# A change to a kernel

A Trainium2 kernel in Tile. Each change is traced through the code before it is run; then its result is given, and at the end why.

## The inputs

From the reference program:

~~~python
kernel_name = 'mk_gnn_preln_d1_gnn_r8_e49cb8'
_drawn_inputs = setup_inputs
def setup_inputs(seed: int=0):
    np.random.seed(seed)
    _w = jnp.asarray
    def _rec_inputs():
        import jax
        import jax.numpy as jnp
        _gk = jax.random.key(seed)
        x = -0.0003713 + 1 * jax.random.normal(jax.random.fold_in(_gk, 1), (6250, 256), jnp.float32)
        src = jax.random.randint(jax.random.fold_in(_gk, 2), (100000,), 0, 6250, jnp.int32)
        dst = jax.random.randint(jax.random.fold_in(_gk, 3), (100000,), 0, 6250, jnp.int32)
        _o = jnp.argsort(dst, stable=True)
        src = src[_o]
        dst = dst[_o]
        return (x, src, dst)
    x, src, dst = _rec_inputs()
    def _L0_gnn_setup():
        import jax, jax.numpy as jnp
        import numpy as np
        N = 6250
        E = 100000
        C = 256
        NOUT = 64
        NL = 4
        def _glorot(key, shape):
            fan_in, fan_out = (shape[-2], shape[-1])
            lim = np.sqrt(6.0 / (fan_in + fan_out)).astype(np.float32)
            return jax.random.uniform(key, shape, jnp.float32, -lim, lim)
        key = jax.random.key(seed)
        ks = jax.random.split(key, 16)
        inp = {'x': jax.random.normal(ks[0], (N, C), jnp.float32), 'src': jax.random.randint(ks[1], (E,), 0, N, jnp.int32), 'dst': jax.random.randint(ks[2], (E,), 0, N, jnp.int32), 'W1s': _glorot(ks[3], (NL - 1, C, C)), 'b1s': jax.random.normal(ks[4], (NL - 1, C), jnp.float32) * 0.01, 'W2s': _glorot(ks[5], (NL - 1, C, C)), 'b2s': jax.random.normal(ks[6], (NL - 1, C), jnp.float32) * 0.01, 'W3s': _glorot(ks[7], (NL - 1, C, C)), 'b3s': jax.random.normal(ks[8], (NL - 1, C), jnp.float32) * 0.01, 'cW1': _glorot(ks[9], (C, C)), 'cb1': jax.random.normal(ks[10], (C,), jnp.float32) * 0.01, 'cW2': _glorot(ks[11], (C, NOUT)), 'cb2': jax.random.normal(ks[12], (NOUT,), jnp.float32) * 0.01, 'cW3': _glorot(ks[13], (NOUT, C)), 'cb3': jax.random.normal(ks[14], (C,), jnp.float32) * 0.01}
        return inp
    _L0_gnn_all = _L0_gnn_setup()
    _L0_gnn_in = {k: v for k, v in _L0_gnn_all.items() if k in ('W1s', 'b1s', 'W2s', 'b2s', 'W3s', 'b3s', 'cW1', 'cb1', 'cW2', 'cb2', 'cW3', 'cb3')}
    del _L0_gnn_all
    return {'x': x, 'src': src, 'dst': dst, 'L0_gnn_W1s': _L0_gnn_in['W1s'], 'L0_gnn_b1s': _L0_gnn_in['b1s'], 'L0_gnn_W2s': _L0_gnn_in['W2s'], 'L0_gnn_b2s': _L0_gnn_in['b2s'], 'L0_gnn_W3s': _L0_gnn_in['W3s'], 'L0_gnn_b3s': _L0_gnn_in['b3s'], 'L0_gnn_cW1': _L0_gnn_in['cW1'], 'L0_gnn_cb1': _L0_gnn_in['cb1'], 'L0_gnn_cW2': _L0_gnn_in['cW2'], 'L0_gnn_cb2': _L0_gnn_in['cb2'], 'L0_gnn_cW3': _L0_gnn_in['cW3'], 'L0_gnn_cb3': _L0_gnn_in['cb3']}
def setup_inputs(seed=0):
    import zlib
    import numpy as np
    out = dict(_drawn_inputs(seed))
    spreads = {}
    factors = {'x': 36.531,
     'L0_gnn_b1s': 64.0,
     'L0_gnn_b2s': 39.015,
     'L0_gnn_b3s': 29.823,
     'L0_gnn_cb1': 200.0,
     'L0_gnn_cb2': 200.0,
     'L0_gnn_cb3': 200.0}
    for name, (base, spread) in spreads.items():
        noise = np.random.default_rng([zlib.crc32(name.encode()), seed]).standard_normal(out[name].shape)
        drawn = base * np.exp(spread * noise) if base else spread * noise
        out[name] = jnp.asarray(drawn.astype(out[name].dtype))
    for name, factor in factors.items():
        out[name] = (out[name] * factor).astype(out[name].dtype)
    return out
~~~

## The kernel

This version passes the check below. Parts that the changes do not touch are left out, as marked.

~~~python
from contextlib import ExitStack
import concourse.bass as bass
import concourse.tile as tile
from concourse import mybir
from concourse.masks import make_identity
from concourse._compat import with_exitstack
F32 = mybir.dt.float32
I32 = mybir.dt.int32
U8 = mybir.dt.uint8
F32R = mybir.dt.float32r
BF16 = mybir.dt.bfloat16
AF = mybir.ActivationFunctionType
OP = mybir.AluOpType
PSUM = bass.MemoryType.PSUM
DRAM = bass.MemoryType.DRAM
P = 128
# ... lines 17 to 36 left out
):
    nc = tc.nc
    N, C = x.shape
    (E,) = src.shape
    NLAYER = W1s.shape[0]
    NOUT = cW2.shape[1]
    EPS = 1e-5
    KC = C // P
    NT = -(-N // P)
    LAST = N - (NT - 1) * P
    EC = -(-E // P)
    NB = NT + 1
    NTILE = (E + NT * (P - 1)) // P
    GR = 16
    NSLOT = -(-(NTILE + 1) // GR) * GR
    AHEAD = 8
    GN = 4
    groups = [(t, min(GN, NT - t)) for t in range(0, NT, GN)]
    const = ctx.enter_context(tc.tile_pool(name="const", bufs=1))
# ... lines 56 to 59 left out
    nc.gpsimd.iota(iota_lo, pattern=[[1, P]], base=0, channel_multiplier=0,
                   allow_small_or_imprecise_dtypes=True)
# ... lines 62 to 69 left out
    slots = dram.tile([P * NSLOT, 1], I32, name="slots")
# ... lines 71 to 91 left out
        for t0, n in groups:
# ... lines 93 to 98 left out
                std = pool.tile([P, 1], F32, name="std")
# ... lines 100 to 107 left out
    with tc.tile_pool(name="prep", bufs=1) as prep, tc.tile_pool(
        name="norm", bufs=2
    ) as norm, tc.tile_pool(
        name="prep_ps", bufs=2, space=PSUM
    ) as pps, tc.tile_pool(name="prep_ps1", bufs=1, space=PSUM) as pps1:
# ... lines 113 to 117 left out
        full, rest = divmod(E, EC)
# ... lines 119 to 133 left out
        hi = prep.tile([P, EC], F32, name="hi")
# ... lines 135 to 145 left out
        nc.gpsimd.iota(before_i, pattern=[[1, P]], base=0, channel_multiplier=-1)
        before = prep.tile([P, P], F32, name="before")
        nc.vector.tensor_scalar(before, before_i, 0.0, None, op0=OP.is_gt)
        iota_t = prep.tile([P, NSLOT], F32, name="iota_t")
        nc.gpsimd.iota(iota_t, pattern=[[1, NSLOT]], base=0, channel_multiplier=0,
                       allow_small_or_imprecise_dtypes=True)
# ... lines 152 to 161 left out
        tiles = prep.tile([P, NB], F32, name="tiles")
        nc.vector.tensor_copy(tiles, tiles_i)
        ends = prep.tile([P, NB], F32, name="ends")
        nc.vector.tensor_tensor_scan(ends, ones_row[:, :NB], tiles, 0.0, op0=OP.mult, op1=OP.add)
        base = prep.tile([P, NB], F32, name="base")
# ... lines 167 to 169 left out
        nc.tensor.matmul(prior, before, cnt, start=True, stop=True)
# ... lines 171 to 180 left out
        first = prep.tile([P, 1], F32, name="first")
        nc.vector.tensor_copy(first[:NB], start_t[:NB])
        begun = prep.tile([P, NSLOT], F32, name="begun")
# ... lines 184 to 197 left out
        slot = prep.tile([P, EC], I32, name="slot")
# ... lines 199 to 201 left out
        nc.vector.tensor_scalar(slot, slot, 7, None, op0=OP.arith_shift_right)
        addr = prep.tile([P, EC], I32, name="addr")
        nc.vector.scalar_tensor_tensor(addr, lane, float(NSLOT), slot, op0=OP.mult, op1=OP.add)
# ... lines 205 to 216 left out
        held = prep.tile([P, NSLOT], I32, name="held")
        ld = nc.sync.dma_start(out=held, in_=slots.rearrange("(p t) one -> p (t one)", p=P))
        for st in scatters:
            tc.add_manual_dep(
                ld.ins, st.name,
                mybir.DependencyInfo(mybir.DependencyClass.Sync, mybir.DependencyReason.DATA),
                reason="the scatters don't wait for each other",
            )
        nc.vector.tensor_scalar(idx, held, 7, None, op0=OP.arith_shift_right)
# ... lines 226 to 228 left out
    wpool = ctx.enter_context(tc.tile_pool(name="weights", bufs=1))
# ... lines 230 to 238 left out
        with nc.allow_non_contiguous_dma(reason="a bias, by partition"):
# ... lines 240 to 246 left out
    layers = []
# ... lines 248 to 257 left out
    work = ctx.enter_context(tc.tile_pool(name="work", bufs=2))
    gath = ctx.enter_context(tc.tile_pool(name="gath", bufs=24))
    hots = ctx.enter_context(tc.tile_pool(name="hots", bufs=AHEAD + 4))
    ps_e = ctx.enter_context(tc.tile_pool(name="ps_e", bufs=3, space=PSUM))
    ps_m = ctx.enter_context(tc.tile_pool(name="ps_m", bufs=5, space=PSUM))
    def aggregate(table):
        rows, hot, at = {}, {}, {}
# ... lines 265 to 272 left out
        with tc.manual_schedule(engines={mybir.EngineType.DVE}):
            for j in range(AHEAD):
                ready(j)
            for j in range(NTILE):
                if j % GR == 0:
                    _, at = nc.values_load_multi_w_load_instructions(
# ... lines 279 to 283 left out
                sums = ps_e.tile([P, C], F32, name="sums")
# ... lines 285 to 287 left out
    def dense(hin, k, w, b, m, width, name):
        mc = -(-m // P)
        mp = min(m, P)
        ht = work.tile([P, KC, GN * P], F32, name=name)
        for i in range(mc):
            ps = ps_m.tile([P, GN * P], F32, name="ps")
# ... lines 294 to 298 left out
    def mlp(weights, mid, table):
        w1, b1, w2, b2, w3, b3 = weights
        for t0, n in groups:
            width = n * P
            ht = work.tile([P, KC, GN * P], F32, name="ht")
            for c in range(KC):
                ps = ps_m.tile([P, GN * P], F32, name="ps")
# ... lines 306 to 309 left out
            h1 = dense(ht, KC, w1, b1, C, width, "h1")
            h2 = dense(h1, KC, w2, b2, mid, width, "h2")
# ... lines 312 to 316 left out
            for i in range(0, n, 2):
                m = min(2, n - i)
                ps = ps_m.tile([P, 2, C], F32, name="ps")
                for q in range(m):
                    cols = slice((i + q) * P, (i + q + 1) * P)
# ... lines 322 to 362 left out
):
    nc = tc.nc
    N, C = x.shape
    (E,) = src.shape
    NLAYER = W1s.shape[0]
    NOUT = cW2.shape[1]
    EPS = 1e-5
    KC = C // P
    NT = -(-N // P)
    LAST = N - (NT - 1) * P
    GD = 4
# ... lines 374 to 379 stand in the diff
    Q = P // 4
    TS = 9
    T = 2 * TS
    CUT = (3, 5)
    ROUNDS = [(3, 3), (4, 4), (0, 5), (1, 6), (2, 7), (None, 8)]
    EB = -(-E // P)
    NEAR = 11 * P
    EC = 892
    FULL = 112
    assert NSUB < P and FULL * EC < E <= FULL * EC + EC + 1
    gone = [(0, 4), (4, 4), (8, 4), (12, 4), (16, 3), (44, 4), (48, 1)]
    panels = [(19, 3), (22, 4), (26, 4), (30, 4), (34, 3), (37, 3), (40, 4), (44, 4)]
# ... lines 392 to 394 left out
    NQ = len(gone)
    PW = 4 * T
    left = [T * sum(n for _, n in gone[:q]) for q in range(NQ + 1)]
    const = ctx.enter_context(tc.tile_pool(name="const", bufs=1))
    dram = ctx.enter_context(tc.tile_pool(name="dram", bufs=1, space=DRAM))
    ps_g = ctx.enter_context(tc.tile_pool(name="ps_g", bufs=1, space=PSUM))
    ps_m = ctx.enter_context(tc.tile_pool(name="ps_m", bufs=2, space=PSUM))
    XY = const.tile([P, NT, 2 * C], F32R, name="XY")
# ... lines 403 to 408 left out
    colf = const.tile([P, P], F32, name="colf")
    cols = const.tile([P, HW], BF16, name="cols")
    lanes = const.tile([P, P], BF16, name="lanes")
# ... lines 412 to 431 left out
    def load_biases(pool):
# ... lines 433 to 442 left out
        def turn():
            ps = ps_m.tile([P, W], F32, name="ps")
# ... lines 445 to 452 left out
    def fused(pool, w3_aps, w1_aps):
# ... lines 454 to 461 left out
        for l in range(NLAYER):
            w3, w1 = loaded[l]
            w3t = pool.tile([P, KC, C], F32, name="w3t", bufs=1)
            for k in range(KC):
                ps = ps_m.tile([P, W], F32, name="ps")
# ... lines 467 to 472 left out
            yield
            w = pool.tile([P, KC + 1, C], F32, name="w31", bufs=1)
            for i in range(KC + 1):
                ps = ps_m.tile([P, W], F32, name="ps")
                for k in range(KC):
                    left = w3t[:, k, i * P:(i + 1) * P] if i < KC else b3b[:, k, :]
                    nc.tensor.matmul(ps[:, :C], left, w1[:, k, :], start=(k == 0),
                                     stop=(k == KC - 1))
                nc.scalar.copy(w[:, i, :], ps[:, :C])
            nc.sync.dma_start(out=w31d[l], in_=w.rearrange("p k c -> p (k c)"))
# ... lines 483 to 492 stand in the diff
            )
    def ask(n):
        for _ in range(min(n, len(asks))):
            to, e, at = asks.pop(0)
# ... lines 497 to 500 left out
            after(got, "edges are asked for a few at a time")
    def look(pool):
        firsts_i = pool.tile([1, EB], I32, name="near_i", bufs=1)
        with nc.allow_non_contiguous_dma(reason="each tile's first destination"):
# ... lines 505 to 514 left out
        low = pool.tile([P, 1], F32, name="low", bufs=1)
        nc.gpsimd.iota(low, pattern=[[0, 1]], base=0, channel_multiplier=64,
                       allow_small_or_imprecise_dtypes=True)
# ... lines 518 to 520 left out
        nc.gpsimd.iota(edge, pattern=[[-GD, GSUB + 1]], base=0, channel_multiplier=0,
                       allow_small_or_imprecise_dtypes=True)
# ... lines 523 to 527 left out
        for h in range(2):
            e0, e1 = h * (EB // 2), EB // 2 if h == 0 else EB
            ps = ps_m.tile([P, W], F32, name="ps")
# ... lines 531 to 534 left out
        at = pool.tile([P, 1], F32, name="at_f", bufs=1)
# ... lines 536 to 540 left out
        near_i = pool.tile([P, NEAR], I32, name="near_i", bufs=1)
        nc.gpsimd.indirect_dma_start(
            out=near_i[:NSUB, :], out_offset=None, in_=dst.rearrange("(o e) -> o e", o=1),
            in_offset=bass.IndirectOffsetOnAxis(ap=at_i[:NSUB, 0:1], axis=1),
        )
        yield
        place_i = pool.tile([P, NQ, PW], I32, name="hi", bufs=1)
        for q, (b, _) in enumerate(gone):
            nc.gpsimd.iota(place_i[:, q, :], pattern=[[1, PW]], base=T * b, channel_multiplier=-TS)
        place = pool.tile([P, 1], F32, name="place", bufs=1)
# ... lines 551 to 563 stand in the diff
                nc.vector.tensor_scalar(junk[:NSUB], near[:NSUB], float(GD * q), None,
                                        op0=OP.is_lt, op1=OP.add, accum_out=less[:NSUB, q:q + 1])
            else:
                nc.scalar.activation(junk2[:NSUB], near[:NSUB], AF.Sign, bias=edge[:NSUB, q:q + 1],
                                     accum_out=less[:NSUB, q:q + 1])
                yield
        nc.vector.tensor_scalar(less[:NSUB, DV:], less[:NSUB, DV:], -0.5, float(NEAR // 2),
                                op0=OP.mult, op1=OP.add)
        first = pool.tile([P, GSUB + 1], F32, name="first", bufs=1)
        nc.vector.tensor_scalar(first[:NSUB], less[:NSUB], at[:NSUB, 0:1], None, op0=OP.add)
        starts = pool.tile([NSUB, GSUB], I32, name="starts", bufs=1)
        nc.vector.tensor_scalar(starts, first[:NSUB, :GSUB], float(E - P), None, op0=OP.min)
        wd = pool.tile([P, GSUB, P], I32, name="wd", bufs=1)
        ws = pool.tile([P, GSUB, P], I32, name="ws", bufs=1)
# ... lines 578 to 582 left out
        sel = pool.tile([P, NQ, PW], F32, name="near_i", bufs=1)
        some = pool.tile([P, NQ, PW], F32, name="rel", bufs=1)
# ... lines 585 to 589 left out
        ps = ps_m.tile([P, W], F32, name="ps")
# ... lines 591 to 598 left out
        for q, (b, _) in enumerate(gone):
# ... lines 600 to 606 left out
        base = pool.tile([P, NQ], F32, name="base", bufs=1)
        nc.vector.tensor_scalar(base[:PW], spread[:PW, :, 1], -1.0, None, op0=OP.add)
        gds = pool.tile([P, 2, NQ, P], I32, name="near_i", bufs=1)
        gd, gs = gds[:, 0], gds[:, 1]
        for q, (_, n) in enumerate(gone):
            for w, e in ((gd, dst), (gs, src)):
                asks.append((w[:n * T, q, :], e, from_i[:n * T, q:q + 1]))
        yield
        H = GSUB // 4
        for q0 in range(0, GSUB, H):
            cut = slice(q0, q0 + H)
            ask(len(asks) - 2 * (GSUB - q0 - H) - 2 * NQ)
# ... lines 619 to 637 stand in the diff
                    for k in range(4):
                        nc.tensor.transpose(ps[:, k * NSUB:(k + 1) * NSUB], t[:NSUB, i + k, :],
                                            ident[:NSUB, :NSUB])
                    nc.scalar.copy(o[:, q0 + i:q0 + i + 4, :],
                                   ps[:, :4 * NSUB].rearrange("p (q s) -> p q s", q=4)[:, :, S0:])
            yield
        ask(len(asks))
        fd = pool.tile([P, NQ, P], F32, name="wd", bufs=1)
        fs = pool.tile([P, NQ, P], F32, name="near", bufs=1)
        for q, (_, n) in enumerate(gone):
            nc.vector.tensor_scalar(fd[:n * T, q, :], gd[:n * T, q, :], base[:n * T, q:q + 1], None,
                                    op0=OP.subtract)
# ... lines 650 to 655 stand in the diff
                nc.tensor.transpose(ps[:, left[q]:left[q + 1]], t[:n * T, q, :],
                                    ident[:n * T, :n * T])
            if o is rel:
                nc.vector.tensor_scalar(o, ps[:, :left[NQ]], -1.0, None, op0=OP.add)
            else:
                nc.vector.tensor_copy(o, ps[:, :left[NQ]])
        yield
# ... lines 663 to 684 left out
        bad = ps_m.tile([P, W], F32, name="ps")
        nc.tensor.matmul(bad[:1, :4], ones[:, 0:1], wrong, start=True, stop=True)
        total = pool.tile([1, 1], F32, name="total", bufs=1)
        nc.vector.tensor_reduce(total, bad[:1, :4], axis=mybir.AxisListType.X, op=OP.add)
        nc.vector.tensor_scalar(good, total, 0.0, None, op0=OP.is_equal)
        yield
    def normed(pool, ps_t, ps_z):
        G = 6
        w1 = load_w("w1_0", W1s[0], pool, nc.scalar, bufs=1)
# ... lines 694 to 700 stand in the diff
            xs[t0] = pool.tile([P, G, C], F32, name="xs", bufs=4)
            if t0 + n == NT and LAST < P:
                nc.gpsimd.memset(xs[t0][:, n - 1, :], 0.0)
            rows_io(x, t0, n, xs[t0], True)
        def moments(s):
            i0, n = pairs[s]
            for i in range(i0, i0 + n):
                stats = pool.tile([P, nc.vector.BN_STATS_DIM], F32, name="stats", bufs=4)
                nc.vector.bn_stats(stats, xs[i // G * G][:, i % G, :])
                nc.vector.bn_aggr(mv[:, i, :], stats)
            if (i0 + n) % G == 0 or i0 + n == NT:
                t0 = (i0 + n - 1) // G * G
# ... lines 713 to 718 stand in the diff
        def scale(s):
            i0, n = pairs[s]
            h[s] = pool.tile([P, 2, C], F32, name="h", bufs=2)
            for i in range(i0, i0 + n):
                nc.scalar.activation(h[s][:, i - i0, :], xs[i // G * G][:, i % G, :], AF.Relu,
                                     bias=shift[:, i:i + 1], scale=rstd[:, i:i + 1])
        def turn(s):
            n = pairs[s][1]
            hs = h.pop(s)
# ... lines 728 to 732 left out
            ht[s] = pool.tile([P, KC, 2 * P], F32, name="ht", bufs=2)
            nc.scalar.copy(ht[s][:, :, :n * P],
                           pt.rearrange("p (c n) -> p c n", c=KC)[:, :, :n * P])
        def times(s):
            n = pairs[s][1]
            t = ht.pop(s)
            zp[s] = ps_z.tile([P, W], F32, name="bp")
            for i in range(n):
                for c in range(KC):
# ... lines 742 to 757 stand in the diff
            rows_io(tables[0], i0, n, zs.pop(s), False)
        for t0 in range(0, 4 * G, G):
            load(t0)
# ... lines 761 to 774 stand in the diff
            name="ps_t", bufs=2, space=PSUM
        ) as ps_t, tc.tile_pool(name="ps_z", bufs=2, space=PSUM) as ps_z:
            looked = look(prep)
# ... lines 778 to 782 left out
            nc.vector.memset(eps, EPS)
            turn_biases, (b1, b2, b3) = load_biases(prep)
            ahead_w = fused(prep, [W3s[l] for l in range(NLAYER)],
# ... lines 786 to 793 stand in the diff
            turn_biases()
            for _ in range(2 * NLAYER):
                next(looked)
                next(ahead_w)
# ... lines 798 to 804 stand in the diff
        work = ctx.enter_context(tc.tile_pool(name="work", bufs=1))
        mat = {}
        weights = {}
        def load_weights(l):
            w2 = load_w("w2", W2s[l] if l < NLAYER else cW2, work, nc.sync)
            if l < NLAYER:
                w3 = work.tile([P, KC + 1, C], F32, name="w3")
                nc.sync.dma_start(out=w3.rearrange("p k c -> p (k c)"), in_=w31d[l])
            else:
                w3 = late.tile([NOUT, C], F32, name="cw3", bufs=1)
                nc.sync.dma_start(out=w3, in_=cW3)
# ... lines 816 to 818 left out
                w3 = (w3, row)
# ... lines 820 to 823 left out
        pairs = {}
        def pair(hots, k):
            if k < len(batches):
                s = batches[k][1]
                pairs[s] = hots.tile([P, 2, GSUB, 2], BF16, name="pairs", bufs=3)
# ... lines 829 to 841 left out
        def high_hot(hots, k):
            if k < len(batches):
                p, s, q0 = batches[k]
                hi = hots.tile([P, BATCH, HW], BF16, name="hi", bufs=2)
                one_hot(hi, cols, pairs[s][:, 0, q0:q0 + BATCH, :], HW)
                hot[k].append(hi)
        def build(hots, ats, ps_b):
# ... lines 849 to 852 left out
            step = 0
            for k, (p, s, q0) in enumerate(batches):
                i, half = divmod(s - 2 * panels[p][0], 2)
                if half == 0 and q0 == 0:
                    at = ats.tile([P, NT, P], U8, name="at", bufs=2)
                lo, hi = hot.pop(k)
                if q0 == 0:
                    pair(hots, k + each)
                for q in range(0, BATCH, 2):
                    if q == 0:
                        low_hot(hots, k + 1)
                    elif q == 2:
                        high_hot(hots, k + 1)
                    bp = ps_b.tile([P, W], F32, name="bp")
# ... lines 867 to 878 stand in the diff
                    if half and q0 + q + 2 == GSUB:
                        own = at[:, panels[p][0] + i, :]
                        nc.vector.tensor_tensor(own, own, ident, OP.add)
                        nc.sync.dma_start(out=mats[p][:, i, :], in_=at.rearrange("p h d -> p (h d)"))
                    yield
        CH = 7
        def fetch(l, p):
            n = panels[p][1]
            c = len(mat.setdefault((l, p), [])) * P
            at = chunks.tile([P, 4, CH * P], U8, name="at", bufs=5)
            nc.sync.dma_start(out=at[:, :n, :], in_=mats[p][:, :, c:c + CH * P])
            mat[l, p].extend(at[:, :n, j * P:(j + 1) * P] for j in range(CH))
        due, jobs, now, free = [], [], [0], [0]
        def later(n, fn):
            due.append((now[0] + n, fn))
# ... lines 894 to 896 left out
        def step(visit):
            g = queue[0]
            first, last = g["first"], g["last"]
# ... lines 900 to 908 left out
        def tick(layer):
# ... lines 910 to 915 left out
            for task in list(jobs):
                first, last, fn = task
# ... lines 918 to 947 left out
        def mlp(l, b0, n, h1, hurry, far):
            w = n * P
            end = l == NLAYER
            mid = NOUT if end else C
            mp = min(mid, P)
            soon = 1 if hurry else 2
            h2 = []
            def second(i):
                if i == 0:
# ... lines 957 to 964 stand in the diff
                m = min(2, n - i)
                w3 = weights[l][1]
                if end:
# ... lines 968 to 971 left out
                    nc.vector.tensor_tensor(xt[:, :m, :], xt[:, :m, :],
                                            w3[1][:, None, :].to_broadcast([P, m, C]), OP.add)
                ps = ps_m.tile([P, W], F32, name="ps")
                for q in range(m):
# ... lines 976 to 986 stand in the diff
                    later(soon, lambda: nc.vector.tensor_tensor(z[:, :m, :], v, xt[:, :m, :],
                                                                OP.add))
                    later(soon + 1, lambda: rows_io(out, b0 + i, m, z, False))
                    return
                z = work.tile([P, 2, C], F32, name="zz", bufs=3)
                later(soon, lambda: nc.vector.tensor_tensor(
                    z[:, :m, :], v, w3[:, KC:, :].to_broadcast([P, m, C]), OP.add))
                def store():
                    rows_io(tables[l + 1], b0 + i, m, z, False)
                    blocks = range(b0 + i, b0 + i + m)
                    kept.update((l, j) for j in blocks)
                    if all((l, j) in used for j in blocks):
                        split(b0 + i, m, z)
                    else:
# ... lines 1001 to 1013 stand in the diff
            queue.append(dict(steps=[seconds, thirds], first=now[0] + wait,
                              last=now[0] + wait + (0 if hurry else SPAN),
                              far=2 if hurry else far, hurry=hurry))
# ... lines 1017 to 1024 stand in the diff
                self.alone = {b + i for b, n, i, _ in self.blocks}
                self.visits = [(g, rounds) for g in range(len(self.blocks)) for rounds in VISITS[l > 0]]
                self.n = len(self.visits)
# ... lines 1028 to 1030 left out
                self.upto = [0]
                for _, rounds in self.visits:
                    self.upto.append(self.upto[-1] + 2 * len(self.tiles(rounds)))
            @staticmethod
# ... lines 1035 to 1046 stand in the diff
                    t = gath.tile([P, C], F32, name="rows")
                    self.rows[g, h, k] = t
                    o = self.blocks[g][3] + h * TS + k
                    got = nc.gpsimd.indirect_dma_start(
                        out=t, out_offset=None, in_=tables[self.l][:, :],
                        in_offset=bass.IndirectOffsetOnAxis(ap=idx[:, o:o + 1], axis=0),
                    )
                    after(got, "rows are asked for evenly over a layer")
                    self.sent += 1
# ... lines 1056 to 1063 stand in the diff
            def one_hots(self, v):
                g, rounds = self.visits[v]
                o = self.blocks[g][3]
                self.hots = {}
                for r in rounds:
                    hot = work.tile([P, 2, 2, Q], F32, name="hot", bufs=6)
                    for i, k in enumerate(ROUNDS[r]):
                        if k is not None:
# ... lines 1072 to 1077 left out
            def add(self):
                v = self.done
                g, rounds = self.visits[v]
                b, n, i, _ = self.blocks[g]
                if rounds[0] == 0:
                    self.sums = sums
                if v == 0:
                    self.one_hots(0)
                end = rounds[-1] == len(ROUNDS) - 1
                for r in rounds:
                    for h in range(2):
                        for m, k in enumerate(ROUNDS[r]):
                            if k is not None:
                                nc.tensor.matmul(
# ... lines 1092 to 1102 stand in the diff
                                        XY[:, b + g, C:].bitcast(F32), OP.add)
                used.add((self.l, b + g, 0))
# ... lines 1105 to 1112 stand in the diff
                    i = g % 2
# ... lines 1114 to 1119 stand in the diff
                        h1 = self.h1
                        for c in range(KC):
                            nc.scalar.activation(h1[:, c, (g - i) * P:(g + 1) * P],
                                                 self.pt[:, c, :(i + 1) * P], AF.Relu,
                                                 bias=b1[self.l][:, c:c + 1])
                    if g == n - 1:
                        mlp(self.l, b, n, h1, b == gone[-1][0], far)
                far = FAR - 2 if b == self.blocks[-2][0] else FAR
                if b == gone[-1][0]:
# ... lines 1129 to 1150 stand in the diff
                if l and late is None:
                    return
                if j % CH == 0:
                    while len(mat.get((l, p), ())) < min(NT, j + 3 * CH):
                        fetch(l, p)
                    if j >= NT - 2 * CH and ready[0] + NT < len(units):
                        fetch(*units[ready[0] + NT][:2])
                n = panels[p][1]
                a = rings.tile([P, W], F32R, name="a")
                o = a[:, :n * P].rearrange("p (i d) -> p i d", i=n)
                if l == 0 or j % 2 == 0:
                    nc.scalar.copy(o, mat[l, p][j])
                else:
                    nc.vector.tensor_copy(o, mat[l, p][j])
                ring[ready[0]] = a
                ready[0] += 1
# ... lines 1167 to 1172 stand in the diff
                tick(layers[l])
                layers[l].advance()
                prepare(u + 1 + (AHEAD if l == 0 else AHEAD + 2))
                if beside is not None:
                    goal = goals[u - PRE]
                    while built[0] < goal:
                        next(beside)
                        built[0] += 1
                a = ring.pop(u)
                for c in range(KC):
                    for half in range(2):
                        o = half * C + c * P
# ... lines 1185 to 1191 stand in the diff
                        used.add((l, j))
                        reload(l, j)
            h1 = work.tile([P, KC, W], F32, name="h1", bufs=2)
            hurry = p == last[l]
            for c in range(KC):
                if hurry and c:
                    nc.vector.tensor_scalar(h1[:, c, :w], agg[c][:, :w], b1[l][:, c:c + 1], 0.0,
                                            op0=OP.add, op1=OP.max)
                else:
                    nc.scalar.activation(h1[:, c, :w], agg[c][:, :w], AF.Relu,
# ... lines 1202 to 1206 left out
        for l, p, j in units[PRE:PRE + NT * (last[0] + 1)]:
            need = GSUB * sum(n for _, n in panels[:p + 1])
            front = (GSUB * panels[p + 1][1]) * min(j + 1, NT - 2 * CH - 3) // (NT - 2 * CH - 3)
            even = GSUB * panels[0][1] + EARLY + (
                total - GSUB * panels[0][1] - EARLY) * (p * NT + j + 1) // ((last[0] + 1) * NT - 2)
            goals.append(min(total, max(need + front, even)))
        late = None
        chunks = ctx.enter_context(tc.tile_pool(name="chunks", bufs=1))
        with tc.tile_pool(name="hots", bufs=1) as hots, tc.tile_pool(
            name="ats", bufs=1
        ) as ats, tc.tile_pool(name="rings", bufs=AHEAD + 2) as rings, tc.tile_pool(
            name="gath", bufs=24
# ... lines 1219 to 1225 stand in the diff
                for _ in range(2):
                    next(beside)
                    built[0] += 1
                tick(layers[0])
                layers[0].advance()
                if built[0] == GSUB * panels[0][1]:
                    for _ in range(3):
                        fetch(0, 0)
            for p in range(last[0] + 1):
                product(0, p, ps_a, beside)
            assert next(beside, None) is None and built[0] == total
        late = ctx.enter_context(tc.tile_pool(name="late", bufs=1))
# ... lines 1238 to 1266 left out
):
    nc = tc.nc
    keep = ctx.enter_context(tc.tile_pool(name="keep", bufs=1))
    good = keep.tile([1, 1], I32, name="good")
    rest = (x, src, dst, W1s, b1s, W2s, b2s, W3s, b3s, cW1, cb1, cW2, cb2, cW3, cb3, out)
    sorted_edges(tc, good, *rest)
    done = nc.values_load(good[0:1, 0:1], min_val=0, max_val=1)
# ... lines 1274 to 1279 left out
def kernel(**inputs):
# ... lines 1281 to 1285 left out
    for name in _INS:
        a = _np.ascontiguousarray(inputs[name])
        arrays[f"in_{name}_dram"] = a
        args.append(nc.dram_tensor(f"in_{name}_dram", a.shape, mybir.dt.from_np(a.dtype), kind="ExternalInput").ap())
    shape, dtype = _OUT
    args.append(nc.dram_tensor("out_0_dram", shape, mybir.dt.from_np(_np.dtype(dtype)), kind="ExternalOutput").ap())
# ... lines 1292 to 1295 left out
~~~

## The check

Each version is built for the chip and then run in the instruction-level simulator with its race detector on. The run must end, and the outputs must be finite and agree with the reference within bounds. A version can fail by a data race, a semaphore race, a deadlock, NaN or inf, wrong values, a read of memory that it has not written, or a refusal by the build. The simulator fills memory that was never written with NaN and refuses most reads of bytes that still belong to an earlier tile. Tile gives a tile its slot at its first write; tiles of one tag take their slots in the order in which the code first writes them, while other ready work may be reordered; a deadlock over slots is found when the kernel is built.

## Change 1, to the kernel above

~~~diff
--- before.py
+++ after.py
@@ -374,6 +374,8 @@
     NSUB = 2 * NT
     GSUB = 64 // GD
     HW = NT * GD
+    STEP = 64
+    assert NT <= STEP and STEP * GD <= 256
     W = 512
     AHEAD = 3
     BATCH = 4
@@ -483,10 +485,11 @@
             load(l + 2)
             yield
     paced, asks = [], []
-    def after(ins, reason):
-        if paced:
+    def after(ins, reason, what=None):
+        what = paced if what is None else what
+        if what:
             tc.add_manual_dep(
-                ins.ins, paced[0],
+                ins.ins, what[0],
                 mybir.DependencyInfo(mybir.DependencyClass.Sync,
                                      mybir.DependencyReason.DATA),
                 reason=reason,
@@ -551,13 +554,13 @@
         nc.gpsimd.iota(place, pattern=[[0, 1]], base=0, channel_multiplier=P,
                        allow_small_or_imprecise_dtypes=True)
         node = pool.tile([P, GSUB], F32, name="node", bufs=1)
-        nc.gpsimd.iota(node, pattern=[[GD, GSUB]], base=0, channel_multiplier=64,
+        nc.gpsimd.iota(node, pattern=[[STEP * GD, GSUB]], base=0, channel_multiplier=STEP * 64,
                        allow_small_or_imprecise_dtypes=True)
         yield
         near = pool.tile([P, NEAR], F32, name="near", bufs=1)
         nc.vector.tensor_scalar(near[:NSUB], near_i[:NSUB], low[:NSUB, 0:1], None, op0=OP.subtract)
         less = pool.tile([P, GSUB + 1], F32, name="less", bufs=1)
-        junk2 = pool.tile([P, NEAR], BF16, name="junk2", bufs=1)
+        junk2 = near_i.bitcast(BF16)[:, :NEAR]
         DV = 11
         for q in range(GSUB + 1):
             if q < DV:
@@ -619,19 +622,15 @@
             r = pool.tile([P, H, P], F32, name="rel", bufs=1)
             f = pool.tile([P, H, P], F32, name="f", bufs=1)
             hi = pool.tile([P, H, P], I32, name="hi", bufs=1)
-            nc.vector.tensor_tensor(r[:NSUB], wd[:NSUB, cut, :],
+            nc.vector.tensor_scalar(hi[:NSUB], ws[:NSUB, cut, :], 7, None,
+                                    op0=OP.arith_shift_right)
+            nc.vector.scalar_tensor_tensor(r[:NSUB], wd[:NSUB, cut, :], float(STEP), hi[:NSUB],
+                                           op0=OP.mult, op1=OP.add)
+            nc.vector.tensor_tensor(r[:NSUB], r[:NSUB],
                                     node[:NSUB, cut, None].to_broadcast([NSUB, H, P]), OP.subtract)
-            nc.vector.tensor_scalar(hi[:NSUB], ws[:NSUB, cut, :], 5, ~3, op0=OP.arith_shift_right,
-                                    op1=OP.bitwise_and)
-            nc.vector.scalar_tensor_tensor(f[:NSUB], r[:NSUB], 1.0, hi[:NSUB],
-                                           op0=OP.add, op1=OP.add)
-            nc.vector.scalar_tensor_tensor(f[:NSUB], r[:NSUB], 0.0, f[:NSUB],
-                                           op0=OP.is_ge, op1=OP.mult)
-            nc.vector.scalar_tensor_tensor(r[:NSUB], r[:NSUB], float(GD - 1), f[:NSUB],
-                                           op0=OP.is_le, op1=OP.mult)
-            hi = pool.tile([P, H, P], I32, name="hi", bufs=1)
-            nc.vector.tensor_scalar(hi[:NSUB], ws[:NSUB, cut, :], P - 1, None, op0=OP.bitwise_and)
-            nc.scalar.copy(f[:NSUB], hi[:NSUB])
+            nc.vector.scalar_tensor_tensor(f[:NSUB], hi[:NSUB], float(-P), ws[:NSUB, cut, :],
+                                           op0=OP.mult, op1=OP.add)
+            yield
             for t, o in ((r, cT), (f, loT)):
                 for i in range(0, H, 4):
                     ps = ps_m.tile([P, W], F32, name="ps")
@@ -650,6 +649,7 @@
             nc.vector.scalar_tensor_tensor(fd[:n * T, q, :], colf[:n * T], skip[:n * T, q:q + 1],
                                            fd[:n * T, q, :], op0=OP.is_ge, op1=OP.mult)
             nc.scalar.copy(fs[:n * T, q, :], gs[:n * T, q, :])
+        yield
         for t, o in ((fd, rel), (fs, idx)):
             ps = ps_m.tile([P, W], F32, name="ps")
             for q, (_, n) in enumerate(gone):
@@ -694,7 +694,7 @@
         mv = pool.tile([P, NT, nc.vector.BN_AGGR_DIM], F32, name="mv", bufs=1)
         rstd = pool.tile([P, NT], F32, name="rstd", bufs=1)
         shift = pool.tile([P, NT], F32, name="shift", bufs=1)
-        xs, h, ht, zp, zs = {}, {}, {}, {}, {}
+        xs, h, ht, zp, zs, stds = {}, {}, {}, {}, {}, []
         pairs = [(i, min(2, NT - i)) for i in range(0, NT, 2)]
         def load(t0):
             n = min(G, NT - t0)
@@ -713,6 +713,10 @@
                 std = pool.tile([P, G], F32, name="std", bufs=2)
                 m = i0 + n - t0
                 nc.scalar.activation(std[:, :m], mv[:, t0:t0 + m, 1], AF.Sqrt, bias=eps)
+                stds.append((s, t0, m, std))
+        def settle(s):
+            while stds and stds[0][0] <= s:
+                _, t0, m, std = stds.pop(0)
                 nc.vector.reciprocal(rstd[:, t0:t0 + m], std[:, :m])
                 nc.vector.scalar_tensor_tensor(shift[:, t0:t0 + m], mv[:, t0:t0 + m, 0], -1.0,
                                                rstd[:, t0:t0 + m], op0=OP.mult, op1=OP.mult)
@@ -742,16 +746,17 @@
                     mm = nc.tensor.matmul(zp[s][:, i * C:(i + 1) * C], t[:, c, i * P:(i + 1) * P],
                                           w1[:, c, :], start=(c == 0), stop=(c == KC - 1))
             paced[:] = [mm.ins.name]
+        def out(s):
+            n = pairs[s][1]
+            zs[s] = pool.tile([P, 2, C], F32, name="zs", bufs=4)
+            nc.vector.tensor_copy(zs[s][:, :n, :],
+                                  zp.pop(s)[:, :n * C].rearrange("p (i c) -> p i c", c=C))
         def high(s):
             i0, n = pairs[s]
-            v = zp[s][:, :n * C].rearrange("p (i c) -> p i c", c=C)
-            nc.scalar.copy(XY[:, i0:i0 + n, :C], v)
-            zs[s] = pool.tile([P, 2, C], F32, name="zs", bufs=2)
-            nc.scalar.copy(zs[s][:, :n, :], v)
+            nc.scalar.copy(XY[:, i0:i0 + n, :C], zs[s][:, :n, :])
         def low(s):
             i0, n = pairs[s]
-            nc.vector.tensor_tensor(XY[:, i0:i0 + n, C:],
-                                    zp.pop(s)[:, :n * C].rearrange("p (i c) -> p i c", c=C),
+            nc.vector.tensor_tensor(XY[:, i0:i0 + n, C:], zs[s][:, :n, :],
                                     XY[:, i0:i0 + n, :C].bitcast(F32), OP.subtract)
         def keep(s):
             i0, n = pairs[s]
@@ -761,14 +766,16 @@
         yield
         for s in range(G):
             moments(s)
+        settle(G)
         yield
         for s in range(len(pairs) + 5):
             if s % (G // 2) == 0 and s and s * 2 + 3 * G < NT:
                 load(s * 2 + 3 * G)
-            for lag, f in ((3, high), (0, scale), (1, turn), (2, times), (-G, moments), (3, low),
-                           (5, keep)):
+            for lag, f in ((3, out), (4, high), (0, scale), (1, turn), (2, times), (-G, moments),
+                           (4, low), (5, keep)):
                 if 0 <= s - lag < len(pairs) and (f is not moments or s - lag >= G):
                     f(s - lag)
+            settle(s + G - 1)
             yield
     with tc.manual_schedule():
         with tc.tile_pool(name="prep", bufs=2) as prep, tc.tile_pool(
@@ -786,8 +793,8 @@
                             [W1s[l + 1] for l in range(NLAYER - 1)] + [cW1])
             next(ahead_w)
             next(looked)
-            for t, n, b in ((cols, HW, 1), (lanes, P, 0), (colf, P, 0)):
-                nc.gpsimd.iota(t, pattern=[[1, n]], base=b, channel_multiplier=0,
+            for t, pattern in ((cols, [[1, NT], [STEP, GD]]), (lanes, [[1, P]]), (colf, [[1, P]])):
+                nc.gpsimd.iota(t, pattern=pattern, base=0, channel_multiplier=0,
                                allow_small_or_imprecise_dtypes=True)
             next(looked)
             next(rows)
@@ -798,7 +805,7 @@
             next(looked)
             for i, _ in enumerate(rows):
                 ask(2)
-                if i >= 4 and i % 4 == 0:
+                if i >= 4 and i % 2 == 0:
                     next(looked, None)
             for _ in looked:
                 pass
@@ -867,12 +874,12 @@
                     for m in range(2):
                         mm = nc.tensor.matmul(bp[:, m * HW:(m + 1) * HW], lo[:, q + m, :],
                                               hi[:, q + m, :], start=True, stop=True)
-                    paced[:] = [mm.ins.name]
+                    passed(BUILD, mm)
                     d = half * 64 + (q0 + q) * GD
                     o = at[:, :, d:d + 2 * GD].rearrange("p h (i d) -> p h i d", i=2)
                     v = bp[:, :2 * HW].rearrange("p (i h d) -> p h i d", i=2, d=GD)
                     step += 1
-                    if step % 4:
+                    if step % 4 or step <= 2 * PRE:
                         nc.scalar.copy(o, v)
                     else:
                         nc.vector.tensor_copy(o, v)
@@ -957,8 +964,9 @@
                     h2.append(work.tile([P, KC, W], F32, name="h2"))
                 ps = ps_m.tile([P, W], F32, name="ps")
                 for c in range(KC):
-                    nc.tensor.matmul(ps[:mp, :w], weights[l][0][:, c, i * P:i * P + mp],
-                                     h1[:, c, :w], start=(c == 0), stop=(c == KC - 1))
+                    mm = nc.tensor.matmul(ps[:mp, :w], weights[l][0][:, c, i * P:i * P + mp],
+                                          h1[:, c, :w], start=(c == 0), stop=(c == KC - 1))
+                    passed(w * FULL32, mm)
                 later(soon, lambda: nc.scalar.activation(h2[0][:mp, i, :w], ps[:mp, :w], AF.Relu,
                                                          bias=b2[l][:mp, i:i + 1]))
             def third(i):
@@ -976,11 +984,12 @@
                     nodes = slice((i + q) * P, (i + q + 1) * P)
                     o = ps[:, q * C:(q + 1) * C]
                     if end:
-                        nc.tensor.matmul(o, h2[0][:mp, 0, nodes], w3[0], start=True, stop=True)
+                        mm = nc.tensor.matmul(o, h2[0][:mp, 0, nodes], w3[0], start=True, stop=True)
                     else:
                         for c in range(KC):
-                            nc.tensor.matmul(o, h2[0][:, c, nodes], w3[:, c, :],
-                                             start=(c == 0), stop=(c == KC - 1))
+                            mm = nc.tensor.matmul(o, h2[0][:, c, nodes], w3[:, c, :],
+                                                  start=(c == 0), stop=(c == KC - 1))
+                    passed((1 if end else KC) * C * FULL32, mm)
                 v = ps[:, :m * C].rearrange("p (q c) -> p q c", c=C)
                 if end:
                     z = work.tile([P, 2, C], F32, name="zz", bufs=3)
@@ -1001,13 +1010,15 @@
                         for j in blocks:
                             reload(l, j)
                     if sum(1 for k, _ in kept if k == l) == NT:
-                        layers[l + 1].begin(now[0])
+                        layers[l + 1].begin()
                         later(1, lambda: load_weights(l + 1))
                 later(2 * soon - 1, store)
             def seconds():
+                passed(BURST)
                 for i in range(-(-mid // P)):
                     second(i)
             def thirds():
+                passed(BURST)
                 for i in range(0, n, 2):
                     third(i)
             wait = 1 if hurry else far - 2
@@ -1017,8 +1028,7 @@
         class Gathered:
             def __init__(self, l):
                 self.l, self.sent, self.done = l, 0, 0
-                self.first = None
-                self.end = ends[l] - TAIL
+                self.first, self.rest, self.turn = None, 0, None
                 self.blocks = [(b, n, i, left[q] + i * T)
                                for q, (b, n) in enumerate(gone) for i in range(n)
                                if l == 0 or (b, n) != panels[-1]]
@@ -1035,12 +1045,17 @@
             def tiles(rounds):
                 return sorted({k for r in rounds for k in ROUNDS[r] if k is not None})
             def meets(self):
-                t = when[min(now[0], len(units))]
-                return self.first is not None and self.done < self.n and t >= self.first + (
+                if self.first is None or self.done == self.n or now[0] < self.rest:
+                    return False
+                return now[0] >= ends[self.l] - 8 or clock[0] >= self.first + (
                     self.upto[self.done + 1] - self.upto[1]) * self.pace
-            def begin(self, t):
-                self.first = when[t] + LEAD
-                self.pace = (when[self.end] - self.first) / (self.upto[-1] - self.upto[1])
+            def begin(self):
+                self.first = clock[0] + LEAD
+                self.end = begun[self.l] + work_of(self.l) - TAIL
+                self.pace = (self.end - self.first) / (self.upto[-1] - self.upto[1])
+            def flow(self):
+                if self.first is not None:
+                    self.send(int((clock[0] - self.first + LEAD) / self.pace) + 1)
             def send(self, upto):
                 while self.sent < min(upto, len(self.order)):
                     g, k, h = self.order[self.sent]
@@ -1056,8 +1071,7 @@
             def advance(self):
                 if self.first is None:
                     return
-                t = when[min(now[0], len(units))]
-                self.send(int((t - self.first + LEAD) / self.pace) + 1)
+                self.flow()
                 while self.meets():
                     self.send(self.upto[self.done + 1])
                     self.add()
@@ -1092,11 +1106,16 @@
                                     self.sums[(2 * h + m) * Q:(2 * h + m + 1) * Q, :C],
                                     self.hots[r, m][:, h, :], self.rows[g, h, k], start=(r == 0),
                                     stop=(r == (len(ROUNDS) - 2 if m == 0 else len(ROUNDS) - 1)))
+                passed(VISIT)
                 self.done += 1
                 if self.done < self.n:
                     self.one_hots(self.done)
                 if end:
+                    if self.turn in jobs:
+                        jobs.remove(self.turn)
+                        self.turn[2]()
                     self.finish(b, n, i, self.sums)
+                    self.rest = now[0] + 4
             def finish(self, b, n, g, sums):
                 u = work.tile([P, C], F32, name="u", bufs=1)
                 nc.vector.tensor_tensor(u, XY[:, b + g, :C].bitcast(F32),
@@ -1105,8 +1124,11 @@
                 if (self.l, b + g, 1) in used:
                     used.add((self.l, b + g))
                     reload(self.l, b + g)
-                later(1, lambda: after(nc.vector.tensor_tensor(u, u, sums[:, :C], OP.add),
-                                       "a full product stands behind the sums"))
+                behind = []
+                later(1, lambda: behind.extend(paced))
+                later(1 if b == gone[-1][0] else 3, lambda: after(
+                    nc.vector.tensor_tensor(u, u, sums[:, :C], OP.add),
+                    "a full product stands behind the sums", behind))
                 def turn():
                     if g % 2 == 0:
                         self.pt = ps_g.tile([P, KC, 2 * P], F32, name="pt")
@@ -1114,6 +1136,7 @@
                     for c in range(KC):
                         nc.tensor.transpose(self.pt[:, c, i * P:(i + 1) * P],
                                             u[:, c * P:(c + 1) * P], ident)
+                    passed(TURN)
                     if i == 1 or g == n - 1:
                         if g < 2:
                             self.h1 = work.tile([P, KC, W], F32, name="h1", bufs=2)
@@ -1129,22 +1152,37 @@
                     later(2, turn)
                 else:
                     job(far - 2, far - 2 + SPAN, turn)
+                    self.turn = jobs[-1]
         EARLY = 8
         PRE = (GSUB * panels[0][1] + EARLY) // 2
         last = [len(panels) - 1 - (l == 0) for l in range(NLAYER + 1)]
         units = [(0, -1, j) for j in range(PRE)] + [
             (l, p, j) for l in range(NLAYER + 1) for p in range(last[l] + 1) for j in range(NT)]
         sums = ps_g.tile([P, W], F32, name="sums")
-        LEAD, TAIL = 100, 8
+        LEAD, TAIL = 21.0, 10.0
+        COLS, FULL32, TURN, VISIT, BUILD, BURST = 0.457e-3, 1.68e-3, 0.4, 1.7, 0.2, 0.3
+        clock = [0.0]
         FAR, SPAN = 7, 6
         ends = [PRE + NT * sum(k + 1 for k in last[:l + 1]) for l in range(NLAYER + 1)]
-        when = [0.0]
-        for l, p, _ in units:
-            beside = panels[p + 1][1] / 3 if l == 0 and p >= 0 else 0
-            when.append(when[-1] + (panels[p][1] + 2 + beside if p >= 0 else 7))
         VISITS = [[[0, 1, 2], [3, 4, 5]], [[0, 1, 2], [3, 4, 5]]]
         layers = [Gathered(l) for l in range(NLAYER + 1)]
         ready, ring = [PRE], {}
+        def work_of(l):
+            t = sum(n for _, n in panels[:last[l] + 1]) * P * NT * 2 * KC * COLS
+            t += len(layers[l].blocks) * (sum(VISIT for _ in VISITS[l > 0]) + TURN)
+            for k, n in ((l, NT - panels[last[l]][1]), (l - 1, panels[-1][1])):
+                mid = NOUT if k == NLAYER else C
+                t += (k >= 0) * n * (-(-mid // P) * (P * KC + C)) * FULL32
+            t += 2 * (len(gone) + last[l]) * BURST
+            if l == 0:
+                t += BUILD * GSUB * sum(n for _, n in panels)
+            return t
+        def passed(t, ins=None):
+            clock[0] += t
+            if ins is not None:
+                paced[:] = [ins.ins.name]
+                for g in layers:
+                    g.flow()
         def prepare(u):
             while ready[0] < min(u, len(units)):
                 l, p, j = units[ready[0]]
@@ -1167,6 +1205,7 @@
         def product(l, p, ps_a, beside):
             b0, n = panels[p]
             w = n * P
+            begun.setdefault(l, clock[0])
             agg = [ps_a.tile([P, W], F32, name="agg") for _ in range(KC)]
             for j in range(NT):
                 u = now[0]
@@ -1185,7 +1224,7 @@
                         mm = nc.tensor.matmul(agg[c][:, :w], XY[:, j, o:o + P], a[:, :w],
                                               start=(j == 0 and half == 0),
                                               stop=(j == NT - 1 and half == 1))
-                paced[:] = [mm.ins.name]
+                    passed(2 * w * COLS, mm)
                 if p == last[l]:
                     used.add((l, j, 1))
                     if (l, j, 0) in used or j not in layers[l].alone:
@@ -1219,7 +1258,8 @@
         ) as gath, tc.tile_pool(
             name="ps_a", bufs=2, space=PSUM
         ) as ps_a, tc.tile_pool(name="ps_b", bufs=2, space=PSUM) as ps_b:
-            layers[0].begin(0)
+            begun = {0: clock[0]}
+            layers[0].begin()
             layers[0].send(layers[0].upto[1])
             beside = build(hots, ats, ps_b)
             while now[0] < PRE:
~~~

### Trace

1. Hunks in order.
   - `STEP = 64` and an assert.
   - `after` gains `what`.
   - `node` is scaled by STEP.
   - `junk2` becomes a BF16 view of `near_i`.
   - `r`/`f`/`hi` use a new code, with a yield added; another yield stands before the `fd`/`fs` transposes.
   - `stds`/`settle` postpone the reciprocal.
   - `out`/`high`/`low` read PSUM once, and `zs` goes from 2 to 4 bufs.
   - `cols` gets a two-level iota.
   - `looked` advances every second row step.
   - `passed` replaces direct writes of `paced` in the build, mlp and product.
   - Gathered is paced by `clock`, with `rest`, `turn` and `behind`; the `u` add is postponed.

2. Encoding. N = 6250 gives NT = 49, so 49 <= 64 and 64*4 = 256 pass the assert. The code is `wd*64 + (ws>>7) - node`, with node = 4096*s + 256*q. For an edge with offset d it is 64*d + h, h in 0..48. Offset 0..3 gives 0..240, which BF16 holds exactly. Can an outside edge match once the masks are gone? d = -1 gives at most -64+48 = -16; d = 4 gives at least 256. Rounding to BF16 cannot bring either into 0..240. The largest product is about 400000, below 2^24, so the fp32 arithmetic the Trainium skill describes for VectorE is exact. `cols` is h + 64*d in (h,d) order, 49*4 = 196 = HW, matching `v`'s "(i h d)" view. Code 0 is now legal, but no printed line uses 0 as padding.

3. `f` = -128*(ws>>7) + ws = ws & 127. Both inputs of each new VectorE operation are SBUF tiles from the same partition. `hi` is written before its readers, and `ws` is loaded by the preceding `ask`. The one `hi` tile per trip follows `place_i` in its tag, as before.

4. `junk2`: `near_i` has 1408 int32, so its BF16 view has 2816 elements and the slice takes 1408. Does ScalarE overwrite values still needed? `near` is computed from `near_i` before the first activation, which reads `near`; the write-after-read is on the tracked tile. The next `near_i`-tag tile, `sel`, is first written after the counting loop.

5. Yields. H = 4 gives four chunks. The new yield falls before any `ps` of that chunk is taken, so no PSUM slot is held across it. Taking `looked` sooner still leaves each chunk behind its own `ask`, and a trailing loop drains it. A gather waits on `paced[0]`, a matmul already issued.

6. `settle`. Before the loop, moments 0..5 append entries at s = 2 and 5; `settle(6)` finishes both. In trip 2, moments(8) appends, and trip 3's `settle(8)` finishes it; scale(6) comes in trip 6. Last: moments(24) at trip 18, settled at trip 19, used at trip 24, with m = 1. Two `std` bufs suffice because entries come three trips apart.

7. `zs` and `zp`. In trip t: times(t-2) runs after out(t-3), so one or two `bp` slots are live. `zs` holds t-3, t-4 and t-5, three of four slots. Trip 29 keeps pair 24, the last. ScalarE writes XY high, then VectorE `low` reads it and `zs`. The local name `out` is not read as the output inside `normed`. Space: +4096 bytes for `zs`, -2816 for `junk2`, net +1280; the total cannot be formed from the printed lines.

8. `passed` names. `begun`, `clock` and the constants are bound before `layers[0].begin()`. `layers[l+1].begin()` runs in `store` of the last panel, whose steps are queued at the end of product(l, last) and run in ticks of product(l+1, 0), after `begun.setdefault`. `rows_io` of the last rows stands before `begin`, so no gather of the next table is issued before its stores are.

9. Does the clock agree with `work_of`? Product: per j, KC calls of 2*w*COLS, as in the formula. Second: per block 2*2*128 columns; third: 2*256; together 1024 = 2*(256+256). For the last layer 256+256 = 512, also equal. Build: one call per step, GSUB per block. Layer 0: 286.6 + 91.2 + 77.4 + 7.8 + 92.8, about 556. So visits end near 546, and `now >= ends - 8` forces the final one. One block takes about 22 units of clock, so no backlog of blocks remains there.

10. Could `send` overrun the 24 `rows` slots? Pace in layer 0 is 525/424 = 1.24, LEAD/pace is 17. At a 10-tile visit falling due, sent minus done is int(2+16.96)+1 = 19. A tick with a width-4 mlp step (3.4+0.3), a turn, a product row and a build call adds about 5.3, or 4.3 gathers: int(23.2)+1 = 24. The limit is just met, not passed. Layer 1's pace is about 1.3, and the last layer's pace near 1.18 meets smaller steps (2.0), giving about 23. `rest` of four ticks can postpone the following 8-tile visit, which starts at about 17 and has room for 7 more. This is close, and the exact job spacing is in lines left out.

11. `sums`. It is one PSUM tile reused by all blocks. The `u` add is now at +3 ticks; does a later visit overwrite it first? `rest = now[0] + 4` makes `meets` false until +4, and `tick` runs before `advance`, so the add is traced first and Tile orders the matmul behind it. For gone[-1] the add is at +1 and the turn at +2.

12. `u`, bufs=1. The next `finish` writes a new `u`; before it, a pending turn is removed from `jobs` and called, after its add. For the `blocks[-2]` group far = 5 gives job(3, ...) beside later(3). The job's window opens in the add's tick; `due` appears to be served in 910-915 ahead of the `jobs` loop, but those lines are left out. `behind` is filled at +1 from `paced`, always an already issued matmul, so it makes no cycle; an empty list merely adds no edge.

13. Build copies move from VectorE to ScalarE in the early steps; both may read PSUM and each tile has its own reader order.

14. No fault follows from the printed lines. The riskiest access is the reuse of `sums` beneath the postponed add, closed by `self.rest = now[0] + 4`; next is the near-full `rows` ring. The forecast is that the version builds and agrees with the reference.

Verdict before the run: it passes the check (chance of passing: 77 in 100).

### Result

The version passed the check. It also gave the right result on a Trainium2 chip.

## Why change 1 passed

A near version deadlocked:

~~~text
DeadlockException: Deadlock detected!
Tile u_4219 (needed by I-4220, InstTensorTensor from kernel.py::1116) is waiting for a slot of tag 'u' (without tag= or offset=, a tile's tag is its name) of pool 'work' (bufs=1); all of that tag's slots are held by u_3935.
If the tiles on a line above must be live at the same time, raise bufs= for their tag or give some of them another tag.
  line 1325, in kernel: with tile.TileContext(nc) as tc:
~~~

From that version to this one:

~~~diff
--- before.py
+++ after.py
@@ -1029,5 +1029,5 @@
             def __init__(self, l):
                 self.l, self.sent, self.done = l, 0, 0
-                self.first = None
+                self.first, self.rest, self.turn = None, 0, None
                 self.blocks = [(b, n, i, left[q] + i * T)
                                for q, (b, n) in enumerate(gone) for i in range(n)
@@ -1046,7 +1046,8 @@
                 return sorted({k for r in rounds for k in ROUNDS[r] if k is not None})
             def meets(self):
-                return self.first is not None and self.done < self.n and (
-                    now[0] >= ends[self.l] - 4 or clock[0] >= self.first + (
-                        self.upto[self.done + 1] - self.upto[1]) * self.pace)
+                if self.first is None or self.done == self.n or now[0] < self.rest:
+                    return False
+                return now[0] >= ends[self.l] - 8 or clock[0] >= self.first + (
+                    self.upto[self.done + 1] - self.upto[1]) * self.pace
             def begin(self):
                 self.first = clock[0] + LEAD
@@ -1111,5 +1112,9 @@
                     self.one_hots(self.done)
                 if end:
+                    if self.turn in jobs:
+                        jobs.remove(self.turn)
+                        self.turn[2]()
                     self.finish(b, n, i, self.sums)
+                    self.rest = now[0] + 4
             def finish(self, b, n, g, sums):
                 u = work.tile([P, C], F32, name="u", bufs=1)
@@ -1148,4 +1153,5 @@
                 else:
                     job(far - 2, far - 2 + SPAN, turn)
+                    self.turn = jobs[-1]
         EARLY = 8
         PRE = (GSUB * panels[0][1] + EARLY) // 2
@@ -1165,6 +1171,7 @@
             t = sum(n for _, n in panels[:last[l] + 1]) * P * NT * 2 * KC * COLS
             t += len(layers[l].blocks) * (sum(VISIT for _ in VISITS[l > 0]) + TURN)
-            mid = NOUT if l == NLAYER else C
-            t += NT * (mid * C // P + max(1, mid // P) * C) * FULL32
+            for k, n in ((l, NT - panels[last[l]][1]), (l - 1, panels[-1][1])):
+                mid = NOUT if k == NLAYER else C
+                t += (k >= 0) * n * (-(-mid // P) * (P * KC + C)) * FULL32
             t += 2 * (len(gone) + last[l]) * BURST
             if l == 0:
~~~

The easiest place to break was the single slot of `u`. `finish` takes it with `bufs=1`, but the readers of that tile are traced later: the add with `sums` up to three ticks on, and the transposes in `turn`, which `job(far - 2, far - 2 + SPAN, turn)` may delay from 5 to 11 ticks (3 to 9 for the group of `blocks[-2]`). The next block's `finish` must not write its `u` first.

The near version's `meets` had no `self.rest` test, so only the pace of the clock kept two final visits apart, and from `ends - 4` on not even that, and `add` called `finish` with no look at a pending turn. The message shows the outcome: u_4219, needed by I-4220, waits while u_3935 holds the only slot. I-4220, at kernel.py line 1116, is the new block's first `tensor_tensor` in `finish`. What it waits for is a postponed reader of the old `u` traced behind it; the message does not say whether that is the add or a transpose.

Here `self.rest = now[0] + 4` keeps the next visit until the add at +3 is traced. Then `jobs.remove(self.turn)` and `self.turn[2]()` issue the old tile's transposes before the next `finish`, so every reader of the old slot is ahead of the new write. The same diff also corrects `work_of` and forces visits from `ends - 8` instead of `ends - 4`; these change when visits fall due, but neither orders the readers of `u`. The rule, that a slot is freed only after all readers and a deadlock over a held one is found when the kernel is built, comes from the message and Tile's slot rule. The final group needs no job: its add is `later(1, ...)` and its turn `later(2, turn)`.

The trace in hindsight. The forecast was right, and step 12 decided it: it takes `u` with `bufs=1` and finds the pending turn called before the next `finish`. Step 14 still ranked `sums` and the `rows` ring above it.

Step 6 is false in "entries come three trips apart". moments(23) ends block 47 and appends in trip 17; moments(24) appends in trip 18. Those are one trip apart. `settle` takes 23 only after 24 is appended, so two `std` tiles are live, which the two bufs just hold.

Step 1 is false in that `passed` replaces direct writes of `paced` in the mlp. The diff removes such writes only in the build and the product; in the mlp the calls are new, so the mlp's matmuls now set `paced` too. The names they set are still those of matmuls already issued, so the verdict does not change.

Steps 10 and 12 rested partly on left-out job and `tick` lines. The pass settles the doubt over the ring of 24 `rows` slots for this build, and that the add comes before the turn for `blocks[-2]`.

To carry over. When a change postpones the readers of a single-slot tile through a job queue, check that every reader of the old tile is traced before the next tile's first write, also where visits are forced near a layer's end.
